# A change to a kernel

A Trainium2 kernel in raw Bass. Each change is traced through the code before it is run; then its result is given, and at the end why.

## The inputs

The reference program's inputs, by name, type and shape:

~~~text
L0_attn_x: float32 [4, 1024, 256]
L0_attn_Wq: float32 [256, 256]
L0_attn_bq: float32 [256]
L0_attn_Wk: float32 [256, 64]
L0_attn_bk: float32 [64]
L0_attn_Wv: float32 [256, 64]
L0_attn_bv: float32 [64]
L0_attn_Wc: float32 [64, 64]
L0_attn_We: float32 [64, 64]
L0_attn_Wo: float32 [256, 256]
L0_attn_bo: float32 [256]
L0_attn_gamma: float32 [256]
L0_attn_beta: float32 [256]
L0_ffn_W_r: float32 [256, 256]
L0_ffn_W_k: float32 [256, 256]
L0_ffn_W_v: float32 [256, 256]
L0_ffn_mu_r: float32 [256]
L0_ffn_mu_k: float32 [256]
~~~

## The kernel

This version passes the check below. Parts that the changes do not touch are left out, as marked.

~~~python
from contextlib import ExitStack
import numpy as np
import concourse.bass as bass
from concourse import mybir
P = 128
ALU = mybir.AluOpType
ACT = mybir.ActivationFunctionType
F32 = mybir.dt.float32
F32R = mybir.dt.float32r
AX_X = mybir.AxisListType.X
LN_EPS = 1e-5
DEN_EPS = 1e-6
def build(nc, x, wq, bq, wk, bk, wv, bv, wc, we, wo, bo, gamma, beta, w_r, w_k, w_v, mu_r, mu_k, out):
    NB, S, D = x.shape
    NC = S // P
    KD = D // P
    G, HD = 4, 16
    KV = G * HD
    HALF = P // 2
    T = NB * P
    XBUF, SLOTS = 3, 6
# ... lines 22 to 24 left out
    with ExitStack() as ctx:
        def sb(name, *shape):
            return ctx.enter_context(nc.sbuf_tensor(name, [P, *shape], F32))
        def pair(name, *shape):
            return [sb(f"{name}{i}", *shape) for i in range(2)]
        def sem(name):
            return ctx.enter_context(nc.semaphore(name))
        def bank(name, *shape):
            return ctx.enter_context(nc.psum_tensor(name, [P, *shape], F32))
# ... lines 34 to 36 left out
        def view(t, start, *shape):
            part = flat(t)[:, start:start + int(np.prod(shape))]
# ... lines 39 to 41 left out
        ps_y = bank("ps_y", 512)
        x0, x1, x2 = bank("ps_x0", 512), bank("ps_x1", 512), bank("ps_x2", 512)
        z0, z1, z2, z3 = (ps_z[:, g, :] for g in range(G))
        ident = sb("ident", P)
        causal = sb("causal", HALF)
# ... lines 47 to 50 left out
        neg_one, neg_half, ln_eps = sb("neg_one", NB), sb("neg_half", NB), sb("ln_eps", NB)
# ... lines 52 to 56 left out
        gamma_bc, beta_bc, bo_bc = sb("gamma_bc", D), sb("beta_bc", D), sb("bo_bc", D)
# ... lines 58 to 60 left out
        x_in = [sb(f"x_in{i}", NB, D) for i in range(XBUF)]
        a_tok, abo_tok, xb_tok = pair("a_tok", NB, D), pair("abo_tok", NB, D), pair("xb_tok", NB, D)
        x2_tok = [sb(f"x2_tok{i}", NB, D) for i in range(3)]
        stats0, mv0, rstd0, neg_mean0, nbias0 = sb("stats0", NB, 6), sb("mv0", NB, 2), sb("rstd0", NB), sb("neg_mean0", NB), sb("nbias0", NB)
# ... lines 65 to 71 left out
        rden, rden_bc = sb("rden", P), pair("rden_bc", NB, 2, P)
# ... lines 73 to 76 left out
        ka_p, wv_p = ([ctx.enter_context(nc.sbuf_tensor(f"{name}_{part}", [P, *shape], F32R)) for part in ("high", "low")]
                      for name, shape in (("ka", (2, T)), ("wv", (KD, D))))
        s_kd = sem("kf_doubled")
        aT_p, wq_p = ([ctx.enter_context(nc.sbuf_tensor(f"{name}_{part}", [P, *shape], F32R)) for part in ("high", "low")]
                      for name, shape in (("aT", (KD, T)), ("wq", (KD, 2, P))))
        wr_p = [ctx.enter_context(nc.sbuf_tensor(f"wr_{part}", [P, KD, D], F32R)) for part in ("high", "low")]
        xr_p, wr_split, s_xrh, s_xrl = aT_p, sem("wr_split"), sem("xr_high"), sem("xr_low")
        s_aTh, s_aTl, wq_split = sem("aT_high"), sem("aT_low"), sem("wq_split")
        s_kah, s_kal, wv_split = sem("kact_high"), sem("kact_low"), sem("wv_split")
# ... lines 86 to 92 stand in the diff
        k_act, tanh_r, out_tok = sb("k_act", 2, T), sb("tanh_r", 2, 512), sb("out_tok", NB, D)
        ffn_in = [view(xk, 0, KD, D), view(xk, KD * D, KD, D), view(xr, 0, KD, D)]
        wq_in = view(xr, KD * D, KD, D)
        wkvT, bkv_lhs = view(k_act, 0, 2, D), view(k_act, 2 * D, 2, P)
        wk_in, wv_in = view(k_act, 2 * D + 2 * P, KD, KV), view(k_act, 2 * D + 2 * P + KD * KV, KD, KV)
        c_in, bias_in = sem("compression_weights_in"), sem("kv_biases_in")
        kv_in, q_in, ffn_w_in, rows_in = sem("kv_weights_in"), sem("q_weights_in"), sem("ffn_weights_in"), sem("rows_in")
        wq_ready, out_stored, x_loaded = sem("wq_ready"), [sem(f"out_stored{i}") for i in range(2)], [sem(f"x_loaded{i}") for i in range(XBUF)]
        pool_link, pool_const, dve_const, bias_lhs = sem("pool_link"), sem("pool_const"), sem("dve_const"), sem("bias_lhs")
        prep_ps, prep_sb, ffn_w_ps, ffn_w_sb = sem("prep_ps"), sem("prep_sb"), sem("ffn_weights_ps"), sem("ffn_weights_ready")
        s_st0, s_rs0, s_nb0, s_a, s_xb, s_ab = (
            sem("stats0_done"), sem("rstd0_done"), sem("nbias0_ready"), sem("a_ready"), sem("xbeta_ready"), sem("abo_ready"))
        s_aT_ps, s_aT, s_q_ps, s_nq, s_eq, s_qf = (
            sem("aT_ps"), sem("aT_ready"), sem("q_ps"), sem("negq"), sem("expq"), sem("qf_ready"))
        s_kv_ps, s_kv, s_ek, s_ekm, s_kf, s_vh, s_vp = (
            sem("kv_ps"), sem("kv_ready"), sem("expk"), sem("expk_min"), sem("kf_ready"), sem("v_half_ready"), sem("v_heads_ready"))
        s_kT_ps, s_kT, s_ks, s_dS_ps, s_tail, s_state = (
            sem("kT_ps"), sem("kT_ready"), sem("ksum_ready"), sem("dstate_ps"), sem("tail_ready"), sem("state_ready"))
        s_prod, s_den_ps, s_rden, s_rb_ps, s_rb = (
            sem("prod_ready"), sem("den_ps"), sem("rden_ready"), sem("rdenbc_ps"), sem("rdenbc_ready"))
        s_sc, s_pr, s_o, s_oT = sem("scores_ps"), sem("probs_ready"), sem("o_ps"), sem("oT_ready")
        s_y_ps, s_y, s_st1, s_rs1, s_t, s_x2 = (
            sem("y_ps"), sem("y_ready"), sem("stats1_done"), sem("rstd1_done"), sem("t_ready"), sem("x2_ready"))
# ... lines 116 to 121 stand in the diff
            sem("gated_ready"), sem("out_ready"))
        LAST = NC - 1
        block = ctx.enter_context(nc.Block())
# ... lines 125 to 138 left out
        ka_value = lambda m: 2 * m + 2 if m < LAST else 2 * (LAST - 2) + 2
        x_value = lambda n: 16 * (n // XBUF) + 16
        @block.sync
        def _(sp):
            def load(n):
                if n >= XBUF:
                    sp.wait_ge(s_xb, n - XBUF + 1)
                    sp.wait_ge(s_a, 4 * (n - XBUF) + 4)
                sp.dma_start(x_in[n % XBUF][:], chunk_at(x, n)).then_inc(x_loaded[n % XBUF], 16)
            def store(m):
                for i in range(2):
# ... lines 150 to 156 stand in the diff
            with nc.allow_non_contiguous_dma(reason="bias and mixing vectors, one element a partition"):
                for dst, src in kv_loads:
                    sp.dma_start(dst, src).then_inc(kv_in, 16)
                for dst, src in bias_loads:
                    sp.dma_start(dst, src).then_inc(bias_in, 16)
                load(1)
                for dst, src in ffn_loads:
                    sp.dma_start(dst, src).then_inc(ffn_w_in, 16)
                for dst, src in row_loads:
                    sp.dma_start(dst, src).then_inc(rows_in, 16)
# ... lines 167 to 176 left out
        def _(pool):
            PL = nc.gpsimd
# ... lines 179 to 187 left out
            def scale_and_bias(n, mv, neg_mean, dst, nbias, stats_done, done, bias_done):
                pool.wait_ge(stats_done, 8 * n + 8)
                PL.tensor_tensor(neg_mean[:], mv[:, :, 0], neg_one[:], ALU.mult).then_inc(bias_done, 1)
# ... lines 191 to 193 left out
                PL.tensor_tensor(nbias[:], neg_mean[:], dst[:], ALU.mult).then_inc(bias_done, 1)
            def norm_x(n):
                if n >= 1:
                    pool.wait_ge(s_a, 4 * n)
                scale_and_bias(n, mv0, neg_mean0, rstd0, nbias0, s_st0, s_rs0, s_nb0)
            def first_norm(m):
                pool.wait_ge(s_st1, 8 * m + 8)
# ... lines 201 to 213 stand in the diff
                scale_and_bias(m, mv2, neg_mean2, rstd2, nbias2, s_st2, s_rs2, s_nb2)
            def add_bo(n):
                pool.wait_ge(s_a, 4 * n + 4)
                if n >= 2:
                    pool.wait_ge(s_y, 2 * n - 2)
                PL.tensor_tensor(abo_tok[n % 2][:], a_tok[n % 2][:], bo_bc[:].unsqueeze(1).to_broadcast([P, NB, D]),
                                 ALU.add).then_inc(s_ab, 1)
            def add_beta(n):
                if n >= 2:
                    pool.wait_ge(s_x2, 4 * n - 4)
                pool.wait_ge(x_loaded[n % XBUF], x_value(n))
# ... lines 225 to 246 left out
            def step(c):
# ... lines 248 to 255 left out
                    add_beta(n)
                    denominator_terms(n)
                    second_norm(m)
# ... lines 259 to 265 stand in the diff
                    if m < 0:
                        add_beta(n)
                        pool.wait_ge(wq_split, 1)
                        PL.tensor_tensor(wq_p[1][:], wq_sb[:], wq_p[0][:].bitcast(F32), ALU.subtract).then_inc(wq_split, 1)
                        pool.wait_ge(wr_split, 1)
                        PL.tensor_tensor(wr_p[1][:], wrT[:], wr_p[0][:].bitcast(F32), ALU.subtract).then_inc(wr_split, 1)
# ... lines 272 to 295 left out
            link(PL.affine_select(out=head_cols[:], in_=head_cols[:], compare_op=ALU.is_ge, fill=0.0, base=0,
                                  pattern=[[P, 2], [-HD, 32]], channel_multiplier=1))
            link(PL.affine_select(out=head_cols[:], in_=head_cols[:], compare_op=ALU.is_ge, fill=0.0, base=HD - 1,
                                  pattern=[[-P, 2], [HD, 32]], channel_multiplier=-1))
            link(PL.memset(ln_eps[:], LN_EPS))
# ... lines 301 to 308 stand in the diff
                link(PL.affine_select(out=half, in_=half, compare_op=ALU.is_ge, fill=0.0, base=0,
                                      pattern=[[1, HALF]], channel_multiplier=-1))
            link(PL.memset(head_rows[:], 0.0))
            for b in range(NB):
                rows = head_rows[32 * b:32 * b + 32, :, :].rearrange("p a (n d) -> p a n d", d=HD)
                last = PL.affine_select(out=rows, in_=rows, compare_op=ALU.not_equal, fill=1.0, base=0,
                                        pattern=[[-8, 2], [-1, 8], [0, HD]], channel_multiplier=1)
                if b < NB - 1:
                    link(last)
            last.then_inc(pool_const, 1)
# ... lines 319 to 325 stand in the diff
            add_beta(0)
            for c in range(LAST):
                step(c)
            finale(LAST)
        @block.tensor
        def _(pe):
            mm, tr = nc.tensor.matmul, nc.tensor.transpose
            def transpose_a(n, k, free):
                pe.wait_ge(s_a, 4 * n + 4)
# ... lines 335 to 347 left out
            def queries(n, a, bk_):
                for k in range(KD):
                    last = mm(bk_[:, :], wq_sb[:, k, a, :], aT[:, k, :], start=(k == 0), stop=(k == KD - 1))
                last.then_inc(s_q_ps, 1)
# ... lines 352 to 383 left out
            def spread_reciprocals(n, banks):
                pe.wait_ge(s_rden, n + 1)
                for a in range(2):
                    for b in range(NB):
                        rows = slice(32 * b, 32 * b + 32)
                        last = mm(banks[b][:, a * P:(a + 1) * P], head_rows[rows, a, :], rden[rows, :],
                                  start=True, stop=True, skip_group_check=True)
                last.then_inc(s_rb_ps, 1)
            def scores(c, b):
                if b == 0:
                    pe.wait_ge(s_kT, 2 * c + 2)
# ... lines 395 to 401 stand in the diff
                for u in range(2):
                    for g in range(G):
                        rows, t0 = slice(32 * g, 32 * g + 32), b * P + HALF * u
                        last = mm(ps_z[:, g, u * P:(u + 1) * P], kfT[c % 2][rows, 2 * b + u, :, :],
                                  qf[c % 2][rows, :, t0:t0 + HALF], start=True, stop=True, skip_group_check=True)
                        if u and g % 2:
                            last.then_inc(s_sc, 1)
            def outputs(c, b):
                if b == 0:
                    pe.wait_ge(s_vp, 4 * c + 4)
                    pe.wait_ge(s_state, 4 * c + 3)
                if c or b:
                    pe.wait_ge(s_oT, 4 * c + b)
                off = (b % 2) * 2 * P
                for u in range(2):
                    slot, t0 = (2 * c + u) % SLOTS, b * P + HALF * u
                    for g in range(G):
                        rows = slice(32 * g, 32 * g + 32)
                        mm(ps_y[rows, off + u * P:off + (u + 1) * P], state[rows, slot, b, :, :],
                           qf[c % 2][rows, :, t0:t0 + HALF], start=(u == 0), stop=False, skip_group_check=True)
                pe.wait_ge(s_pr, 8 * c + 2 * b + 2)
                for u in range(2):
                    for g in range(G):
                        last = mm(ps_y[32 * g:32 * g + 32, off + u * P:off + (u + 1) * P], v_pad[c % 2][:, b, u, g, :, :],
                                  probs[b % 2][:, g, u * P:(u + 1) * P], start=False, stop=True, skip_group_check=True)
                last.then_inc(s_o, 1)
            def out_projection(m, i, bk_):
                for b in (2 * i, 2 * i + 1):
                    pe.wait_ge(s_oT, 4 * m + b + 1)
                    for a in range(2):
                        last = mm(bk_[:, (b % 2) * D:(b % 2 + 1) * D], oT[m % 2][:, a, b, :], wo_sb[:, a, :],
                                  start=(a == 0), stop=(a == 1))
                last.then_inc(s_y_ps, 1)
            def transpose_z(m, bk0, bk1):
                for b in range(NB):
                    pe.wait_ge(s_z, 4 * m + b + 1)
                    for k, bk_ in ((0, bk0), (1, bk1)):
                        last = tr(bk_[:, b * P:(b + 1) * P], z_tok[:, b, k * P:(k + 1) * P], ident[:])
                        if b == NB - 1:
                            last.then_inc(s_zT_ps, 1)
# ... lines 442 to 465 left out
            def mix_v(m, i, bk_):
                pe.wait_ge(s_ka, 2 * m + 2)
                for b in (2 * i, 2 * i + 1):
                    for k in range(KD):
                        last = mm(bk_[:, (b % 2) * D:(b % 2 + 1) * D], k_act[:, k, b * P:(b + 1) * P], wvT[:, k, :],
                                  start=(k == 0), stop=(k == KD - 1))
                last.then_inc(s_v_ps, 1)
            def mix_v_parts(m, i, bk_):
                pe.wait_ge(s_kah, ka_value(m))
                for b in (2 * i, 2 * i + 1):
                    out = bk_[:, (b % 2) * D:(b % 2 + 1) * D]
                    for k in range(KD):
                        for part in range(2):
                            mm(out, ka_p[0][:, k, b * P:(b + 1) * P], wv_p[part][:, k, :], start=(k == 0 and part == 0), stop=False)
                    if b == 0:
                        pe.wait_ge(s_kal, ka_value(m))
# ... lines 482 to 487 stand in the diff
                        last = tr(bk_[:, (k * KD + n) * P:(k * KD + n + 1) * P], ffn_in[i][:, n, k * P:(k + 1) * P], ident[:])
                last.then_inc(ffn_w_ps, 1)
            def step(c):
                n, m, f = c + 1, c - 1, c - 2
                if f >= 0:
                    pe.wait_ge(s_den, c + 1)
                    if f >= 1:
                        pe.wait_ge(s_gt, 2 * f - 1)
                    transpose_z(f, x0, x1)
                transpose_a(n, 0, (s_gt, 2 * f) if f >= 1 else (s_kT, 2 * c + 2))
                if f >= 0:
                    pe.wait_ge(s_pr, 8 * c + 2)
# ... lines 500 to 573 left out
                if f >= 0:
                    pe.wait_ge(wv_split, 2)
                    mix_v_parts(f, 0, x1)
                    pe.wait_ge(s_kT, 2 * n + 2)
                    mix_v_parts(f, 1, x2)
# ... lines 579 to 603 stand in the diff
                pe.wait_ge(s_y, 2 * m + 2)
                out_projection(c, 1, x0)
                mix_k(f, 1, z1)
                mix_r(f, 0, z2)
                mix_r(f, 1, z3)
                pe.wait_ge(s_zT, 2 * f + 2)
                mix_v(f, 0, x1)
                pe.wait_ge(s_y, 2 * c + 2)
                transpose_z(m, x0, x2)
                pe.wait_ge(s_oT, 4 * c + 4)
# ... lines 614 to 624 left out
                pe.wait_ge(s_gt, 2 * f + 1)
                mix_v(m, 0, x1)
                pe.wait_ge(s_gt, 2 * f + 2)
# ... lines 628 to 631 left out
                mix_k(c, 1, z1)
                pe.wait_ge(s_th, 2 * m + 1)
                pe.wait_ge(wr_split, 2)
                mix_r_parts(0, z2)
# ... lines 636 to 644 stand in the diff
            pe.wait_ge(pool_link, 2)
            keep_busy(9)
            pe.wait_ge(pool_const, 1)
# ... lines 648 to 650 left out
            for i, w in enumerate((wk_in, wv_in)):
                for k in range(KD):
                    last = tr(z1[0:64, i * D + k * P:i * D + (k + 1) * P], w[:, k, :], ident[:])
            last.then_inc(prep_ps, 1)
# ... lines 655 to 661 stand in the diff
                    mm(ps_y[:, (k * 2 + i) * KV:(k * 2 + i + 1) * KV], wkvT[0:64, i, k * P:(k + 1) * P],
                       cewe[0:64, :], start=True, stop=True)
            pe.wait_ge(bias_lhs, 1)
            for i in range(2):
# ... lines 666 to 684 stand in the diff
            scores(0, 0)
            pe.wait_ge(pool_const, 2)
# ... lines 687 to 693 left out
        def _(act):
            AC = nc.scalar
            def copy(dst, src, **kw):
                return AC.activation(dst, src, ACT.Copy, **kw)
            def a_out(n, k):
                if n >= 1:
                    act.wait_ge(s_q_ps, 2 * n)
                act.wait_ge(s_aT_ps, 2 * n + k + 1)
                copy(aT[:, k, :], (x2, x0)[k][:, :]).then_inc(s_aT, 1)
# ... lines 703 to 709 left out
            def queries(n, a, bk_):
                act.wait_ge(s_q_ps, 2 * n + a + 1)
                if n >= 1:
                    act.wait_ge(s_qf, 2 * n - 1 + a)
                AC.activation(eq[:, a, :], bk_[:, :], ACT.Relu, bias=neg_bq[:, a:a + 1], scale=-1.0).then_inc(s_nq, 1)
                act.wait_ge(s_nq, 2 * n + a + 1)
                AC.activation(eq[:, a, :], eq[:, a, :], ACT.Exp, scale=-1.0).then_inc(s_eq, 1)
# ... lines 717 to 734 left out
            def keys_transposed(n):
# ... lines 736 to 738 left out
                for j in range(2):
                    copy(kfT[n % 2][:, :, j, :], x2[:, :].rearrange("p (r s) -> p r s", s=HALF),
                         scale=row_mask[:, j:j + 1]).then_inc(s_kT, 1)
            def reciprocals(n):
                act.wait_ge(s_rb_ps, n + 1)
                if n >= 2:
                    act.wait_ge(s_oT, 4 * n - 4)
                copy(rden_bc[n % 2][:].rearrange("p b a t -> p b (a t)"), ps_z[:, :, 0:2 * P]).then_inc(s_rb, 1)
            def normalise_x(n):
                act.wait_ge(x_loaded[n % XBUF], x_value(n))
                act.wait_ge(s_nb0, 2 * n + 2)
                if n >= 2:
                    act.wait_ge(s_aT_ps, 2 * n - 2)
                    act.wait_ge(s_ab, n - 1)
# ... lines 753 to 761 stand in the diff
                act.wait_ge(s_nb2, 2 * m + 2)
                if m >= 1:
                    act.wait_ge(s_zT_ps, 2 * m)
                for b in range(NB):
                    AC.activation(z_tok[:, b, :], x2_tok[m % 3][:, b, :], ACT.Identity, bias=nbias2[:, b:b + 1],
                                  scale=rstd2[:, b:b + 1]).then_inc(s_z, 1)
            def shift_z(m, bk0, bk1):
                if m >= 1:
                    act.wait_ge(s_xr, 2 * m)
                copy(zT[:, :, :, 0], zT[:, :, :, P]).then_inc(s_zcar, 1)
                act.wait_ge(s_zcar, m + 1)
                for k, bk_ in ((0, bk0), (1, bk1)):
                    act.wait_ge(s_zT_ps, 2 * m + k + 1)
                    copy(zT[:, k, :, 1:P + 1], bk_[:, :].rearrange("p (b t) -> p b t", b=NB)).then_inc(s_zT, 1)
# ... lines 776 to 790 left out
            def step(c):
# ... lines 792 to 798 left out
                if c == 0:
                    act.wait_ge(ffn_w_ps, 1)
                    copy(flat(wrT), x1[:, :]).then_inc(ffn_w_sb, 1)
                if f < 0:
                    reciprocals(c)
                if f >= 0:
                    for k in range(KD):
                        act.wait_ge(s_aT, 2 * n + k + 1)
                        copy(aT_p[0][:, k, :], aT[:, k, :]).then_inc(s_aTh, 1)
                if n + 1 < NC:
                    normalise_x(n + 1)
                keys(n)
# ... lines 811 to 817 stand in the diff
                    act.wait_ge(ffn_w_sb, 1)
                    copy(flat(wr_p[0]), flat(wrT)).then_inc(wr_split, 1)
                if f >= 0:
                    gate_r(f, 1, x2)
# ... lines 822 to 825 left out
                if c == 0:
                    act.wait_ge(ffn_w_ps, 2)
                    copy(flat(wkT), x1[:, :]).then_inc(ffn_w_sb, 1)
# ... lines 829 to 831 left out
                if c == 0:
                    act.wait_ge(ffn_w_ps, 3)
                    copy(flat(wvT), x1[:, :], scale=0.5).then_inc(ffn_w_sb, 1)
                    act.wait_ge(ffn_w_sb, 3)
                    copy(flat(wv_p[0]), flat(wvT)).then_inc(wv_split, 1)
                keys_transposed(n)
                if m >= 0:
# ... lines 839 to 854 stand in the diff
                normalise_z(c)
                shift_z(c, x0, x2)
                gate_r(m, 0, z2)
                gate_r(m, 1, z3)
                for k in range(KD):
                    act.wait_ge(s_xr, 2 * c + k + 1)
                    copy(xr_p[0][:, k, :], xr[:, k].rearrange("p b t -> p (b t)")).then_inc(s_xrh, 1)
# ... lines 862 to 870 left out
            act.wait_ge(prep_ps, 1)
            copy(wcT[0:64, :], z0[0:64, 0:64])
# ... lines 873 to 883 stand in the diff
                            wq_in[:, k, :].rearrange("p (g a m) -> p a g m", g=G, a=2))
            last.then_inc(wq_ready, 1)
# ... lines 886 to 896 stand in the diff
            for c in range(LAST):
                step(c)
            finale(LAST)
        @block.vector
        def _(dve):
            V = nc.vector
            def row_stats(src, stats, done, value, rows):
                for b in rows:
                    V.bn_stats(stats[:, b, :], src[:, b, :]).then_inc(done, 1)
            def row_means(stats, mv, done, value):
                dve.wait_ge(done, value + NB)
                V.memset(wait_carrier[:], 0.0)
                for b in range(NB):
                    V.bn_aggr(mv[:, b, :], stats[:, b, :]).then_inc(done, 1)
            def norm_x(n):
                dve.wait_ge(x_loaded[n % XBUF], x_value(n))
                if n >= 1:
                    dve.wait_ge(s_nb0, 2 * n)
                row_stats(x_in[n % XBUF], stats0, s_st0, 8 * n, range(NB))
                row_means(stats0, mv0, s_st0, 8 * n)
# ... lines 917 to 933 left out
            def queries(n, a, bk_):
                dve.wait_ge(s_eq, 2 * n + a + 1)
                V.scalar_tensor_tensor(out=qf[n % 2][:, a, :], in0=bk_[:, :], scalar=bq_1[:, a:a + 1],
                                       in1=eq[:, a, :], op0=ALU.add, op1=ALU.max).then_inc(s_qf, 1)
# ... lines 938 to 961 left out
            def mask(c, b):
                if c or b >= 2:
                    dve.wait_ge(s_o, 4 * c + b - 1)
                dve.wait_ge(s_sc, 8 * c + 2 * b + 2)
                V.tensor_tensor(probs[b % 2][:].rearrange("p g (r s) -> p g r s", s=HALF),
                                ps_z[:, :, 0:2 * P].rearrange("p g (r s) -> p g r s", s=HALF),
                                causal[:].unsqueeze(1).unsqueeze(1).to_broadcast([P, G, 4, HALF]),
                                ALU.mult).then_inc(s_pr, 2)
            def divide(c, b):
                dve.wait_ge(s_o, 4 * c + b + 1)
                if b == 0:
# ... lines 973 to 980 stand in the diff
                                rden_bc[c % 2][:, b, :, :].rearrange("p a (u s) -> p a u s", u=2), ALU.mult).then_inc(s_oT, 1)
            def add_residual(m, i, bk_):
                if i == 0:
                    dve.wait_ge(s_ab, m + 1)
                    if m >= 1:
                        dve.wait_ge(s_x2, 4 * m)
                        dve.wait_ge(s_rs1, 2 * m)
                dve.wait_ge(s_y_ps, 2 * m + i + 1)
                V.tensor_tensor(y_tok[:, 2 * i:2 * i + 2, :], bk_[:, :].rearrange("p (b d) -> p b d", b=2),
                                abo_tok[m % 2][:, 2 * i:2 * i + 2, :], ALU.add).then_inc(s_y, 1)
                dve.wait_ge(s_y, 2 * m + i + 1)
# ... lines 992 to 1020 stand in the diff
                dve.wait_ge(s_dz, 2 * m + k + 1)
                V.scalar_tensor_tensor(out=dst[:, k], in0=dz[:, k], scalar=mu[:, k:k + 1],
                                       in1=zT[:, k, :, 0:P], op0=ALU.mult, op1=ALU.add).then_inc(done, 1)
            def token_difference(m):
                for k in range(KD):
                    dve.wait_ge(s_zT, 2 * m + k + 1)
                    V.tensor_tensor(dz[:, k], zT[:, k, :, 1:P + 1], zT[:, k, :, 0:P], ALU.subtract).then_inc(s_dz, 1)
            for_k, for_r = (xk, mu_k_col, s_xk, s_k_ps), (xr, mu_r_col, s_xr, s_r_ps)
            def gate(m, i, bk_):
                dve.wait_ge(s_th, 2 * m + i + 1)
                dve.wait_ge(s_v_ps, 2 * m + i + 1)
                V.scalar_tensor_tensor(out=tanh_r[:, i, :], in0=tanh_r[:, i, :], scalar=1.0, in1=bk_[:, :],
                                       op0=ALU.add, op1=ALU.mult).then_inc(s_gt, 1)
# ... lines 1034 to 1075 left out
            def low_part(m, n):
                dve.wait_ge(s_kah, ka_value(m) - 1 + n)
                if m >= 1:
                    dve.wait_ge(s_v_ps, 2 * m)
                V.tensor_tensor(ka_p[1][:, n, :], k_act[:, n, :], ka_p[0][:, n, :].bitcast(F32), ALU.subtract).then_inc(s_kal, 1)
            def short_step(c, n, m):
# ... lines 1082 to 1086 left out
                else:
                    keys_values(n)
                    mask(c, 1)
# ... lines 1090 to 1102 stand in the diff
                mask(c, 3)
                divide(c, 2)
                reciprocal(n)
                divide(c, 3)
# ... lines 1107 to 1120 stand in the diff
                divide(c, 3)
                second_residual(m)
                token_shift(f, 0, *for_r)
                token_shift(f, 1, *for_r)
                second_stats(m)
# ... lines 1126 to 1139 stand in the diff
                token_shift(c, 0, *for_r)
                token_shift(c, 1, *for_r)
                for k in range(KD):
                    dve.wait_ge(s_xrh, k + 1)
                    V.tensor_tensor(xr_p[1][:, k, :], xr[:, k].rearrange("p b t -> p (b t)"), xr_p[0][:, k, :].bitcast(F32),
                                    ALU.subtract).then_inc(s_xrl, 1)
                gate(m, 0, x1)
# ... lines 1147 to 1163 stand in the diff
            dve.wait_ge(bias_in, BIAS_IN)
            dve.wait_ge(dve_const, 1)
            for i in range(2):
                last = V.tensor_scalar(bkv_lhs[0:64, i, :], ones[0:64, :], bkv_col[0:64, i:i + 1], None, ALU.mult)
# ... lines 1168 to 1175 stand in the diff
            norm_x(1)
# ... lines 1177 to 1193 stand in the diff
_INS = ['L0_attn_x', 'L0_attn_Wq', 'L0_attn_bq', 'L0_attn_Wk', 'L0_attn_bk', 'L0_attn_Wv', 'L0_attn_bv', 'L0_attn_Wc',
        'L0_attn_We', 'L0_attn_Wo', 'L0_attn_bo', 'L0_attn_gamma', 'L0_attn_beta', 'L0_ffn_W_r', 'L0_ffn_W_k',
        'L0_ffn_W_v', 'L0_ffn_mu_r', 'L0_ffn_mu_k']
# ... lines 1197 to 1211 left out
~~~

## The check

Each version is built for the chip and then run in the instruction-level simulator with its race detector on. The run must end, and the outputs must be finite and agree with the reference within bounds. A version can fail by a data race, a semaphore race, a deadlock, NaN or inf, wrong values, a read of memory that it has not written, or a refusal by the build. The simulator fills memory that was never written with NaN and refuses most reads of bytes that still belong to an earlier tile.

## Change 1, to the kernel above

~~~diff
--- before.py
+++ after.py
@@ -86,7 +86,7 @@
         y_tok, z_tok = sb("y_tok", NB, D), sb("z_tok", NB, D)
         stats1, mv1, rstd1 = sb("stats1", NB, 6), sb("mv1", NB, 2), sb("rstd1", NB)
         neg_mean1, nbias1 = sb("neg_mean1", NB), sb("nbias1", NB)
-        s_nb1, s_n1, s_yg, s_xg = sem("nbias1_ready"), sem("y_scaled"), sem("y_gamma"), sem("x2_by_pool")
+        s_nb1, s_n1 = sem("nbias1_ready"), sem("y_scaled")
         stats2, mv2, rstd2, neg_mean2, nbias2 = sb("stats2", NB, 6), sb("mv2", NB, 2), sb("rstd2", NB), sb("neg_mean2", NB), sb("nbias2", NB)
         zT, dz = sb("zT", KD, NB, P + 1), sb("dz", KD, NB, P)
         xk, xr = sb("xk", KD, NB, P), sb("xr", KD, NB, P)
@@ -116,6 +116,8 @@
         s_st2, s_rs2, s_nb2, s_z = sem("stats2_done"), sem("rstd2_done"), sem("nbias2_ready"), sem("z_ready")
         s_zT_ps, s_zcar, s_zT, s_dz, s_xk, s_xr = (
             sem("zT_ps"), sem("zshift_ready"), sem("zT_ready"), sem("dz_ready"), sem("xk_ready"), sem("xr_ready"))
+        s_vl, s_gl = sem("last_v_ps"), sem("last_gated")
+        s_var = sem("first_variance_ready")
         s_last, s_den = sem("last_out_ready"), sem("den_ready")
         s_k_ps, s_rl, s_ka, s_r_ps, s_th, s_v_ps, s_gt, s_out = (
             sem("k_ps"), sem("relu_ready"), sem("kact_ready"), sem("r_ps"), sem("tanh_ready"), sem("v_ps"),
@@ -150,7 +152,7 @@
                     if m < LAST:
                         sp.wait_ge(s_out, 2 * m + i + 1)
                     else:
-                        sp.wait_ge(s_last, i + 1)
+                        sp.wait_ge(s_last, 2 * i + 2)
                     sp.dma_start(chunk_at(out, m)[:, 2 * i:2 * i + 2, :],
                                  out_tok[:, 2 * i:2 * i + 2, :]).then_inc(out_stored[i], 16)
             load(0)
@@ -201,13 +203,15 @@
                 if m >= 1:
                     pool.wait_ge(s_x2, 4 * m)
                 rstd(rstd1, mv1, s_rs1, 2 * m + 1)
-            def scale_residual(rows):
-                for b in rows:
-                    pool.wait_ge(s_n1, b + 1)
-                    PL.tensor_tensor(y_tok[:, b, :], y_tok[:, b, :], gamma_bc[:], ALU.mult).then_inc(s_yg, 1)
-                for b in rows:
-                    pool.wait_ge(s_yg, b + 1)
-                    PL.tensor_tensor(x2_tok[0][:, b, :], y_tok[:, b, :], xb_tok[0][:, b, :], ALU.add).then_inc(s_xg, 1)
+            def scale_residual(m):
+                for b in range(NB + 1):
+                    if b < NB:
+                        pool.wait_ge(s_n1, b + 1)
+                        PL.tensor_tensor(y_tok[:, b, :], y_tok[:, b, :], gamma_bc[:], ALU.mult).then_inc(s_t, 1)
+                    if b:
+                        pool.wait_ge(s_t, b)
+                        PL.tensor_tensor(x2_tok[m % 3][:, b - 1, :], y_tok[:, b - 1, :], xb_tok[m % 2][:, b - 1, :],
+                                         ALU.add).then_inc(s_x2, 1)
             def second_norm(m):
                 if m >= 1:
                     pool.wait_ge(s_z, 4 * m)
@@ -259,7 +263,7 @@
                 else:
                     if m >= 0:
                         scale_and_bias(m, mv1, neg_mean1, rstd1, nbias1, s_st1, s_rs1, s_nb1)
-                        scale_residual((0, 1))
+                        scale_residual(m)
                     else:
                         pool.wait_ge(s_kf, 2 * n + 2)
                     add_bo(n)
@@ -301,8 +305,15 @@
             link(PL.memset(neg_one[:], -1.0))
             PL.memset(neg_half[:], -0.5).then_inc(pool_const, 1)
             pool.wait_ge(pool_const, 1)
-            norm_x(0)
-            pool.wait_ge(s_a, 4)
+            for h in range(2):
+                rows = slice(2 * h, 2 * h + 2)
+                pool.wait_ge(s_var, h + 1)
+                PL.tensor_tensor(rstd0[:, rows], rstd0[:, rows], neg_half[:, rows], ALU.pow).then_inc(s_rs0, 1)
+            PL.tensor_tensor(neg_mean0[:], mv0[:, :, 0], neg_one[:], ALU.mult).then_inc(s_nb0, 1)
+            pool.wait_ge(s_rs0, 2)
+            pool.wait_ge(s_nb0, 1)
+            PL.tensor_tensor(nbias0[:], neg_mean0[:], rstd0[:], ALU.mult).then_inc(s_nb0, 1)
+            norm_x(1)
             link(PL.memset(causal[:], 1.0))
             for u in range(2):
                 half = causal[HALF * u:HALF * u + HALF, :]
@@ -319,7 +330,6 @@
             pool.wait_ge(pool_const, 2)
             PL.memset(zT[:], 0.0).then_inc(pool_const, 1)
             pool.wait_ge(pool_const, 3)
-            norm_x(1)
             pool.wait_ge(rows_in, ROWS_IN)
             pool.wait_ge(s_prod, 1)
             add_bo(0)
@@ -395,7 +405,7 @@
                     pe.wait_ge(s_qf, 2 * c + 2)
                     if c:
                         pe.wait_ge(s_pr, 8 * c)
-                elif b == 1 and c < LAST:
+                elif b == 1:
                     pe.wait_ge(s_rb, c + 1)
                 else:
                     pe.wait_ge(s_pr, 8 * c + 2 * b)
@@ -482,6 +492,18 @@
                     for k in range(KD):
                         last = mm(out, ka_p[1][:, k, b * P:(b + 1) * P], wv_p[0][:, k, :], start=False, stop=(k == KD - 1))
                 last.then_inc(s_v_ps, 1)
+            def mix_v_by_batch(m, banks):
+                pe.wait_ge(s_kah, ka_value(m))
+                pe.wait_ge(s_zT, 2 * m + 2)
+                for b, bk_ in enumerate(banks):
+                    for k in range(KD):
+                        for part in range(2):
+                            mm(bk_[:, 0:D], ka_p[0][:, k, b * P:(b + 1) * P], wv_p[part][:, k, :], start=(k == 0 and part == 0), stop=False)
+                    if b == 0:
+                        pe.wait_ge(s_kal, ka_value(m))
+                    for k in range(KD):
+                        last = mm(bk_[:, 0:D], ka_p[1][:, k, b * P:(b + 1) * P], wv_p[0][:, k, :], start=False, stop=(k == KD - 1))
+                    last.then_inc(s_vl, 1)
             def ffn_weight(i, bk_):
                 for k in range(KD):
                     for n in range(KD):
@@ -579,25 +601,21 @@
                 scores(n, 0)
             def finale(c):
                 m, f = c - 1, c - 2
-                pe.wait_ge(s_gt, 2 * f - 1)
-                pe.wait_ge(s_oT, 4 * c)
+                pe.wait_ge(s_den, c + 1)
+                out_projection(m, 0, x0)
+                pe.wait_ge(s_pr, 8 * c + 2)
+                spread_reciprocals(c, (z0, z1, z2, z3))
+                outputs(c, 0)
+                scores(c, 1)
                 pe.wait_ge(s_gt, 2 * f)
-                spread_reciprocals(c, (ps_y, x2, x0, x1))
-                pe.wait_ge(s_pr, 8 * c + 2)
-                scores(c, 1)
-                pe.wait_ge(s_rb, c + 1)
-                outputs(c, 0)
-                pe.wait_ge(s_rb, c + 2)
-                out_projection(m, 0, x2)
+                transpose_z(f, x1, x2)
+                outputs(c, 1)
                 scores(c, 2)
-                pe.wait_ge(s_rb, c + 4)
-                transpose_z(f, x0, x1)
-                outputs(c, 1)
-                scores(c, 3)
-                pe.wait_ge(s_zT, 2 * f + 1)
+                pe.wait_ge(s_y, 2 * m + 1)
                 out_projection(m, 1, x0)
                 outputs(c, 2)
-                pe.wait_ge(s_y, 2 * m + 1)
+                scores(c, 3)
+                pe.wait_ge(s_zT, 2 * f + 2)
                 out_projection(c, 0, x2)
                 outputs(c, 3)
                 mix_k(f, 0, z0)
@@ -636,9 +654,8 @@
                 pe.wait_ge(s_th, 2 * m + 2)
                 mix_r_parts(1, z3)
                 pe.wait_ge(s_gt, 2 * m + 1)
-                mix_v_parts(c, 0, x1)
                 pe.wait_ge(s_gt, 2 * m + 2)
-                mix_v_parts(c, 1, ps_y)
+                mix_v_by_batch(c, (x1, ps_y, x0, x2))
             def keep_busy(count):
                 for _ in range(count):
                     mm(z3[:, 0:P], ident[:], ident[:], start=True, stop=True)
@@ -655,7 +672,12 @@
             keep_busy(2)
             pe.wait_ge(prep_sb, 1)
             mm(z0[0:64, 128:128 + KV], wcT[0:64, :], we_in[0:64, :], start=True, stop=True).then_inc(prep_ps, 1)
-            keep_busy(1)
+            for b in range(NB):
+                pe.wait_ge(s_a, b + 1)
+                for k, bk_ in ((0, x2), (1, x0)):
+                    last = tr(bk_[:, b * P:(b + 1) * P], a_tok[0][:, b, k * P:(k + 1) * P], ident[:])
+                    if b == NB - 1:
+                        last.then_inc(s_aT_ps, 1)
             pe.wait_ge(prep_sb, 2)
             for i in range(2):
                 for k in range(KD):
@@ -666,19 +688,12 @@
                 last = mm(ps_y[:, 256 + i * KV:256 + (i + 1) * KV], bkv_lhs[0:64, i, :], cewe[0:64, :],
                           start=True, stop=True)
             last.then_inc(prep_ps, 1)
-            for b in range(NB):
-                pe.wait_ge(s_a, b + 1)
-                for k, bk_ in ((0, x2), (1, x0)):
-                    last = tr(bk_[:, b * P:(b + 1) * P], a_tok[0][:, b, k * P:(k + 1) * P], ident[:])
-                    if b == NB - 1:
-                        last.then_inc(s_aT_ps, 1)
-            keep_busy(3)
             pe.wait_ge(prep_sb, 3)
             keys_values(0)
             pe.wait_ge(wq_ready, 1)
             queries(0, 0, x1)
+            queries(0, 1, z0)
             keys_transposed(0)
-            queries(0, 1, z0)
             pe.wait_ge(s_kv, 2)
             state_increments(0)
             keep_busy(6)
@@ -753,9 +768,9 @@
                 for b in range(NB):
                     AC.activation(a_tok[n % 2][:, b, :], x_in[n % XBUF][:, b, :], ACT.Identity, bias=nbias0[:, b:b + 1],
                                   scale=rstd0[:, b:b + 1]).then_inc(s_a, 1)
-            def normalise_y(rows):
-                act.wait_ge(s_nb1, 2)
-                for b in rows:
+            def normalise_y(m):
+                act.wait_ge(s_nb1, 2 * m + 2)
+                for b in range(NB):
                     AC.activation(y_tok[:, b, :], y_tok[:, b, :], ACT.Identity, bias=nbias1[:, b:b + 1],
                                   scale=rstd1[:, b:b + 1]).then_inc(s_n1, 1)
             def normalise_z(m):
@@ -811,7 +826,7 @@
                 if f >= 0:
                     gate_r(f, 0, x1)
                 if c == 1:
-                    normalise_y((0, 1))
+                    normalise_y(m)
                 double_keys(n)
                 if c == 0:
                     copy(flat(wq_p[0]), flat(wq_sb)).then_inc(wq_split, 1)
@@ -839,16 +854,13 @@
                     normalise_z(m)
             def finale(c):
                 m, f = c - 1, c - 2
-                act.wait_ge(s_rb_ps, c + 1)
-                act.wait_ge(s_oT, 4 * c - 4)
-                for b, bk_ in ((0, ps_y), (1, x2), (2, x0), (3, x1)):
-                    copy(rden_bc[c % 2][:, b].rearrange("p a t -> p (a t)"), bk_[:, 0:2 * P]).then_inc(s_rb, 1)
-                shift_z(f, x0, x1)
+                reciprocals(c)
+                shift_z(f, x1, x2)
                 channel_k(f, 0, z0)
                 channel_k(f, 1, z1)
                 gate_r(f, 0, z2)
+                normalise_z(m)
                 gate_r(f, 1, z3)
-                normalise_z(m)
                 shift_z(m, x0, x2)
                 channel_k(m, 0, z0)
                 channel_k(m, 1, z1)
@@ -873,11 +885,11 @@
             copy(wkvT[0:64, :, :].rearrange("p i n -> p (i n)"), z1[0:64, :]).then_inc(prep_sb, 1)
             act.wait_ge(prep_ps, 2)
             copy(cewe[0:64, :], z0[0:64, 128:128 + KV]).then_inc(prep_sb, 1)
+            a_out(0, 0)
+            a_out(0, 1)
             act.wait_ge(prep_ps, 3)
             copy(flat(wkv_sb), ps_y[:, 0:256])
             copy(bkv_bc[:], ps_y[:, 256:384]).then_inc(prep_sb, 1)
-            a_out(0, 0)
-            a_out(0, 1)
             act.wait_ge(q_in, Q_IN)
             for k in range(KD):
                 last = copy(wq_sb[:, k, :, :].rearrange("p a (g m) -> p a g m", g=G),
@@ -886,11 +898,12 @@
             act.wait_ge(dve_const, 2)
             keys(0)
             queries(0, 0, x1)
+            queries(0, 1, z0)
             act.wait_ge(s_kT_ps, 1)
+            act.wait_ge(s_ks, 4)
             for j in range(2):
                 copy(kfT[0][:, :, j, :], x2[:, :].rearrange("p (r s) -> p r s", s=HALF),
                      scale=row_mask[:, j:j + 1]).then_inc(s_kT, 1)
-            queries(0, 1, z0)
             values(0)
             state_blocks(0)
             act.wait_ge(pool_const, 3)
@@ -973,8 +986,6 @@
                     dve.wait_ge(s_rb, c + 1)
                     if c >= 2:
                         dve.wait_ge(s_y_ps, 2 * c - 2)
-                elif c == LAST:
-                    dve.wait_ge(s_rb, c + b + 1)
                 off = (b % 2) * 2 * P
                 V.tensor_tensor(oT[c % 2][:, :, b, :].rearrange("p a (u s) -> p a u s", u=2),
                                 ps_y[:, off:off + 2 * P].rearrange("p (u a s) -> p a u s", u=2, a=2),
@@ -992,29 +1003,28 @@
                 row_stats(y_tok, stats1, s_st1, 8 * m, (2 * i, 2 * i + 1))
                 if i == 1:
                     row_means(stats1, mv1, s_st1, 8 * m)
-            def centre(m, rows=range(NB)):
+            def centre(m):
                 dve.wait_ge(s_st1, 8 * m + 8)
-                for b in rows:
+                for b in range(NB):
                     V.scalar_tensor_tensor(out=y_tok[:, b, :], in0=y_tok[:, b, :], scalar=mv1[:, b, 0:1], in1=gamma_bc[:],
-                                           op0=ALU.subtract, op1=ALU.mult).then_inc(s_t, NB // len(rows))
-            def second_residual(m, rows=range(NB)):
+                                           op0=ALU.subtract, op1=ALU.mult).then_inc(s_t, 1)
+            def second_residual(m):
                 dve.wait_ge(s_rs1, 2 * m + 2)
                 dve.wait_ge(s_xb, m + 1)
                 if m >= 3:
                     dve.wait_ge(s_out, 2 * m - 4)
                     dve.wait_ge(s_z, 4 * m - 8)
-                for i, b in enumerate(rows):
-                    dve.wait_ge(s_t, 4 * m + (i + 1) * (NB // len(rows)))
+                for b in range(NB):
+                    dve.wait_ge(s_t, 4 * m + b + 1)
                     V.scalar_tensor_tensor(out=x2_tok[m % 3][:, b, :], in0=y_tok[:, b, :], scalar=rstd1[:, b:b + 1],
-                                           in1=xb_tok[m % 2][:, b, :], op0=ALU.mult, op1=ALU.add).then_inc(s_x2, NB // len(rows))
-            def second_stats(m):
+                                           in1=xb_tok[m % 2][:, b, :], op0=ALU.mult, op1=ALU.add).then_inc(s_x2, 1)
+            def second_stats(m, rows=range(NB)):
                 if m >= 1:
                     dve.wait_ge(s_nb2, 2 * m)
-                else:
-                    dve.wait_ge(s_xg, 2)
-                dve.wait_ge(s_x2, 4 * m + 4)
-                row_stats(x2_tok[m % 3], stats2, s_st2, 8 * m, range(NB))
-                row_means(stats2, mv2, s_st2, 8 * m)
+                dve.wait_ge(s_x2, 4 * m + rows[-1] + 1)
+                row_stats(x2_tok[m % 3], stats2, s_st2, 8 * m, rows)
+                if rows[-1] == NB - 1:
+                    row_means(stats2, mv2, s_st2, 8 * m)
             def token_shift(m, k, dst, mu, done, read):
                 if m >= 1:
                     dve.wait_ge(read, 2 * m)
@@ -1090,13 +1100,12 @@
                 key_features(n)
                 divide(c, 0)
                 mask(c, 2)
-                if m >= 0:
-                    centre(m, (2, 3))
-                    second_residual(m, (2, 3))
                 queries(n, 0, x0)
                 if m >= 0:
-                    second_stats(m)
+                    second_stats(m, (0, 1))
                 queries(n, 1, x1)
+                if m >= 0:
+                    second_stats(m, (2, 3))
                 divide(c, 1)
                 states(n)
                 key_sums(n)
@@ -1107,14 +1116,14 @@
             def finale(c):
                 m, f = c - 1, c - 2
                 mask(c, 0)
+                add_residual(m, 0, x0)
+                divide(c, 0)
                 mask(c, 1)
-                divide(c, 0)
+                divide(c, 1)
                 mask(c, 2)
-                add_residual(m, 0, x2)
-                divide(c, 1)
-                mask(c, 3)
                 add_residual(m, 1, x0)
                 divide(c, 2)
+                mask(c, 3)
                 token_shift(f, 0, *for_k)
                 token_shift(f, 1, *for_k)
                 centre(m)
@@ -1126,14 +1135,14 @@
                 add_residual(c, 0, x2)
                 add_residual(c, 1, x0)
                 centre(c)
-                gate(f, 0, x1)
                 second_residual(c)
-                gate(f, 1, ps_y)
                 token_shift(m, 0, *for_k)
                 token_shift(m, 1, *for_k)
                 second_stats(c)
                 token_shift(m, 0, *for_r)
                 token_shift(m, 1, *for_r)
+                gate(f, 0, x1)
+                gate(f, 1, ps_y)
                 token_difference(c)
                 token_shift(c, 0, *for_k)
                 token_shift(c, 1, *for_k)
@@ -1147,17 +1156,29 @@
                 gate(m, 1, ps_y)
                 low_part(c, 0)
                 low_part(c, 1)
-                for i, bk_ in ((0, x1), (1, ps_y)):
-                    gate(c, i, bk_)
+                for b in range(NB):
+                    i, cols = b // 2, slice((b % 2) * D, (b % 2 + 1) * D)
+                    dve.wait_ge(s_th, 2 * c + i + 1)
+                    dve.wait_ge(s_vl, b + 1)
+                    V.scalar_tensor_tensor(out=tanh_r[:, i, cols], in0=tanh_r[:, i, cols], scalar=1.0,
+                                           in1=(x1, ps_y, x0, x2)[b][:, 0:D], op0=ALU.add, op1=ALU.mult).then_inc(s_gl, 1)
                     dve.wait_ge(out_stored[i], 16 * c)
-                    dve.wait_ge(s_gt, 2 * c + i + 1)
-                    V.tensor_tensor(out_tok[:, 2 * i:2 * i + 2, :], tanh_r[:, i].rearrange("p (b d) -> p b d", b=2),
-                                    x2_tok[c % 3][:, 2 * i:2 * i + 2, :], ALU.add).then_inc(s_last, 1)
+                    dve.wait_ge(s_gl, b + 1)
+                    V.tensor_tensor(out_tok[:, b, :], tanh_r[:, i, cols], x2_tok[c % 3][:, b, :], ALU.add).then_inc(s_last, 1)
             for t in (*v_pad, v_half, tail[1]):
                 V.memset(t[:], 0.0)
             V.memset(state[:, 0, :, :, :], 0.0).then_inc(s_state, 1)
             V.memset(ones[:], 1.0).then_inc(dve_const, 1)
-            norm_x(0)
+            dve.wait_ge(x_loaded[0], x_value(0))
+            for h in range(2):
+                rows = slice(2 * h, 2 * h + 2)
+                row_stats(x_in[0], stats0, s_st0, 0, (2 * h, 2 * h + 1))
+                dve.wait_ge(s_st0, 4 * h + 2)
+                V.memset(wait_carrier[:], 0.0)
+                for b in (2 * h, 2 * h + 1):
+                    V.bn_aggr(mv0[:, b, :], stats0[:, b, :]).then_inc(s_st0, 1)
+                dve.wait_ge(s_st0, 4 * h + 4)
+                V.tensor_scalar(rstd0[:, rows], mv0[:, rows, 1], LN_EPS, None, ALU.add).then_inc(s_var, 1)
             dve.wait_ge(pool_const, 1)
             for j in range(2):
                 V.tensor_reduce(row_mask[:, j:j + 1], head_cols[:, 0, j:8:2], AX_X, ALU.add)
@@ -1168,8 +1189,8 @@
             last.then_inc(bias_lhs, 1)
             def norm_x_scale(n):
                 dve.wait_ge(s_st0, 8 * n + 8)
-                dve.wait_ge(s_rs0, 2 * n + 2)
-                for b in range(NB):
+                for b in range(NB):
+                    dve.wait_ge(s_rs0, 2 * n + (2 if n else b // 2 + 1))
                     V.tensor_scalar(a_tok[n % 2][:, b, :], x_in[n][:, b, :], mv0[:, b, 0:1], rstd0[:, b:b + 1], ALU.subtract,
                                     ALU.mult).then_inc(s_a, 1)
             norm_x_scale(0)
@@ -1177,17 +1198,17 @@
             dve.wait_ge(q_in, Q_IN)
             V.tensor_scalar(neg_bq[:], bq_col[:], -1.0, None, ALU.mult)
             V.tensor_scalar(bq_1[:], bq_col[:], 1.0, None, ALU.add).then_inc(dve_const, 1)
+            norm_x_scale(1)
             dve.wait_ge(prep_sb, 3)
             keys_values(0)
             key_features(0)
-            norm_x_scale(1)
             queries(0, 0, x1)
-            dve.wait_ge(s_kT, 2)
             key_sums(0)
             queries(0, 1, z0)
             states(0)
             prepare_denominators()
             dve.wait_ge(rows_in, ROWS_IN)
+            dve.wait_ge(pool_const, 2)
             for c in range(LAST):
                 step(c)
             finale(LAST)
~~~

### Trace

1. The diff, hunk by hunk.
- Semaphores: `s_yg` and `s_xg` go; `s_vl`, `s_gl` and `s_var` come.
- SP: the last store waits `s_last` at `2*i+2`.
- Pool: `scale_residual(m)` does all four rows, on `s_t` and `s_x2`; the first norm is split in halves; `norm_x(1)` moves before the constants.
- PE: the `scores` wait; new `mix_v_by_batch`; finale reordered, banks z0..z3, x0, x1, x2, ps_y; start-up transposes move earlier and `queries(0, 1, z0)` precedes `keys_transposed(0)`.
- ACT: `normalise_y(m)` four rows; finale uses `reciprocals(c)` and `shift_z(f, x1, x2)`, and `normalise_z(m)` precedes `gate_r(f, 1, z3)`; start-up `a_out` is earlier and the kfT copies wait `s_ks` 4.
- DVE: `divide` loses a wait; `centre` and `second_residual` lose their row argument; `second_stats` splits by rows; finale, gates, tail and start-up are reordered.

2. First norm. Does `s_st0` still total 8? For h=0 two bn_stats give 2, the wait is 2, two bn_aggr give 4, the wait is 4, then `s_var` 1. For h=1: 6, wait 6, 8, wait 8, `s_var` 2. Pool raises rstd0[:, 0:2] after `s_var` 1 and rstd0[:, 2:4] after 2; `s_rs0` ends at 2. `neg_mean0` reads all of mv0 after `s_var` 2, so both halves are complete. `s_nb0` ends at 2, which DVE's `norm_x(1)` needs. `neg_half` is covered by `pool.wait_ge(pool_const, 1)`.

3. `norm_x_scale(0)` waits `b // 2 + 1`: rows 0 and 1 at `s_rs0` 1, rows 2 and 3 at 2, matching the halves. For n=1 it waits 4. Pool's rewrite of rstd0 for n=1 waits `s_a` 4, after all of DVE's reads in `norm_x_scale(0)`. The removed `pool.wait_ge(s_a, 4)` is carried by `pool.wait_ge(s_a, 4 * n)` in `norm_x(1)`.

4. Could Pool's early `norm_x(1)` block? It needs `s_st0` 16, from DVE after `x_loaded[1]`, `s_nb0` 2 and `pool_const` 1. All are given without `pool_const` 2, since load(1) has no wait before it. The causal mask and head_rows now come later than DVE's `norm_x_scale(1)`, so that chain no longer orders causal before `mask`. The new `dve.wait_ge(pool_const, 2)` ahead of the steps does. PE and ACT have `pool_const` 2 and 3 waits of their own. The body of `prepare_denominators` is left out.

5. PE start-up. The transposes write x2 and x0 while the printed prep uses z0, z1, z3 and ps_y. PE waits `s_a` 1..4, and DVE produces these before it waits `prep_sb` 3. ACT posts `prep_sb` 2 before `a_out(0, 0)`, and `s_aT_ps` 2 comes before PE's `prep_sb` 2 wait. No cycle forms there. z0 for `queries(0, 1, z0)` was last read by the cewe copy, ordered by `prep_sb` 2.

6. The x2 bank during kfT: DVE's `key_sums(0)` loses `s_kT` 2 and ACT gains `s_ks` 4, so the order of the two readers flips. ACT runs both queries, then waits. DVE needs `s_eq` 1 before `key_sums(0)`, which ACT posts earlier; PE issues both queries before `keys_transposed(0)`, so that side closes. Whether `key_sums` waits `s_kT_ps` inside, and whether it posts four, stands in left-out lines. The steps call `key_sums(n)` right after `states(n)`, with no printed wait that covers it, so some wait must be inside it or in the left-out body of `states(n)`; which one is not visible.

7. Residual of chunk 0 (c=1, m=0). ACT writes y_tok row b after `s_nb1` 2, behind all bn_stats by `s_st1` 8. Pool scales row b at `s_n1` b+1, posts `s_t` b+1, then adds row b−1 after `s_t` b. For b=4 only the add of row 3 runs. Totals: `s_t` 4, `s_x2` 4, the values the old mixed counts reached. DVE for m=1 waits `s_x2` 4 in `add_residual` before touching y_tok, so its `s_t` increments 5..8 follow Pool's. `first_norm(1)` waits `s_x2` 4 before rewriting rstd1, after ACT's reads through `s_n1` 4.

8. `second_stats(0, (0, 1))` waits `s_x2` 2 and posts `s_st2` 2; rows (2, 3) wait 4 and reach 4, and `row_means` waits 4 and ends at 8. Pool's adds complete without needing the DVE queries between them, since ACT's `normalise_y` needs only `s_nb1`.

9. Finale, reciprocals. PE waits `s_pr` 8c+2, so `mask(c, 0)` has read z0..z3; spread writes columns 0..255; ACT copies and posts `s_rb` c+1; `scores(c, 1)` waits that. `divide(c, 0)` also waits c+1, so dropping the per-batch wait loses nothing: one copy fills all of rden_bc.

10. Finale, x banks. x0 is free on `s_den` c+1, the same gate with which the step opens its x0 transpose. x1 and x2 were last written by `mix_v_parts` in the last step and read by the gates up to `s_gt` 2f; PE waits 2f. `out_projection(m, 1, x0)` follows `s_y` 2m+1, `out_projection(c, 0, x2)` follows `s_zT` 2f+2, and `out_projection(c, 1, x0)` follows `s_y` 2m+2.

11. Interleaving of PE and DVE. DVE: mask0, residual0, divide0, mask1, divide1, mask2, residual1, divide2, mask3. PE: projection0, spread, outputs0, scores1, transposes, outputs1, scores2, projection1, outputs2, scores3, projection of c, outputs3. residual0 needs projection0; divide0 needs outputs0 and `s_rb`; outputs1 needs divide0 and mask1; mask2 needs scores2; residual1 needs projection1; outputs2 needs divide1 and mask2; mask3 needs scores3, which needs `s_pr` 8c+6; outputs3 needs divide2 and mask3. Each waits only on earlier items. `mix_k(f, 0, z0)` follows outputs3's `s_pr` 8c+8.

12. The gates of f now come after `token_shift(m, …)` and `second_stats(c)`. Do those need `s_gt` 2f+1? transpose_z(m) in PE precedes the printed `s_gt` 2f+1 wait; `normalise_z(c)` and `shift_z(c)` precede `gate_r(m, …)` on ACT. `second_residual(c)` waits `s_out` 2c−4, chunk c−3 only. Pool's finale, which must supply `s_dz` for f and m, is left out; a wait on `s_gt` of f ahead of those would be a cycle, and no printed line shows one. `normalise_z(m)` ahead of `gate_r(f, 1)` needs only second_stats(m), which precedes both gates.

13. The tail. `mix_v_by_batch` uses x1 and ps_y after `s_gt` 2m+1 and 2m+2, x0 and x2 after `s_zT` 2c+2. Each batch has its own bank, opened once by start, so no group clears another's bits, the danger the Trainium skill's PSUM page names. `s_vl` 1..4 gates DVE per bank, so PE never writes the bank being read. `low_part` still waits `s_v_ps` 2c, from chunk m. `s_gl` b+1 orders tanh_r, `s_last` reaches 2 and 4, and `out_stored[i]` 16c guards out_tok.

14. Weighing. No printed line gives a cycle, an unordered access or a wrong count. The riskiest access is DVE's read of x2 in `key_sums(0)`: the printed `act.wait_ge(s_ks, 4)` separates ACT's read from it, while its order after PE lies in a hidden body. Second comes the late gate against Pool's hidden finale. The forecast is a pass, with deadlock the likeliest alternative.

Verdict before the run: it passes the check (chance of passing: 77 in 100).

### Result

The version passed the check. It also gave the right result on a Trainium2 chip.

## Why change 1 passed

A near version failed with a data race:

~~~text
RaceCondition: Single-core race (core 0)
READ(causal) without proper synchronization with prior op WRITE(causal) which is Pool instruction #22, but this READ is only synchronized with Pool instructions through #20.
Prior Instruction I-157 :  PL Memset out=[dt.float32@causal_set:[[64, 128], [1, 64]]] mode=Const constant=1065353216  update:S[pool_link]++1
Current Instruction I-3491 : DVE TensorTensor out=[dt.float32@probs0_set:[[1024, 128], [1, 1024]]] in=[dt.float32@ps_z_set:[[2048, 128], [512, 4], [1, 256]], dt.float32@causal_set:[[64, 128], [0, 4], [0, 4], [1, 64]]] op=AluOpType.mult  update:S[probs_ready]+=2
~~~

From that version to this one (the hunks that bear on the fault; 4 others are left out):

~~~diff
--- before.py
+++ after.py
@@ -1201,4 +1209,5 @@
             prepare_denominators()
             dve.wait_ge(rows_in, ROWS_IN)
+            dve.wait_ge(pool_const, 2)
             for c in range(LAST):
                 step(c)
~~~

The easiest place to break was the order between Pool's fill of `causal` and DVE's first `mask`. Change 1 moves Pool's `norm_x(1)` ahead of `link(PL.memset(causal[:], 1.0))`. In the kernel before it, `norm_x(1)` followed `pool.wait_ge(pool_const, 3)`, so DVE's `dve.wait_ge(s_rs0, ...)` at 4 in `norm_x_scale(1)` also put the mask constants behind it. After the move that wait proves only work before the fill.

Nor does `s_sc` help the first mask: PE issues `scores(0, 0)` before its own `pe.wait_ge(pool_const, 2)`.

The line that keeps it right is DVE's `dve.wait_ge(pool_const, 2)` ahead of `for c in range(LAST)`. Pool posts that second count on the last `head_rows` select, after the `causal` instructions, which `link` chains (its body is left out).

The near version lacked that line. Its message names the pair: I-157, the memset of `causal` (Pool #22), against I-3491, a DVE multiply into `probs0`, with DVE synchronized only through Pool #20. I-157 updates `pool_link`, on which no printed DVE line waits. That #20 belongs to the early `norm_x(1)`, and that I-3491 is `mask(0, 0)`, is likely. The rule, that an access needs a semaphore path from the earlier write on another engine, comes from the message and the Bass code. The four other differing hunks are not printed here.

The trace in hindsight. The forecast was right. Step 4 decided it: it saw the lost chain and closed it with the added `pool_const` wait. Its clause that the mask constants "now come later than DVE's `norm_x_scale(1)`" is false, though: they follow Pool's `norm_x(1)`, and no printed semaphore orders them against DVE's scaling, either way.

Step 1 is false in "`norm_x(1)` moves before the constants": it moves before `causal`, `head_rows` and `zT`, while `neg_one` and `neg_half` are still filled ahead of it. Step 12 is false in "needs only second_stats(m)": `normalise_z(m)` also waits `s_nb2` at 2m+2 and `s_zT_ps` at 2m, which `transpose_z(f, x1, x2)` meets.

Step 6 rested on the hidden body of `key_sums`, and step 12 on the left-out lines that raise `s_dz`. The result settles both for the check: no race on x2 and no deadlock from the late gates. Step 14 ranked x2 as riskiest, where the near run showed `causal`.

To carry over. When a change moves a producer's later work ahead of its constant fills, check whether a consumer's wait on that work was also what ordered the constants, and look for a direct wait on them before the first read.
